# Tokenizer attention: half of the weight spread moved from TensorE to SP-queue DMA, with a smaller pixel-halving buffer

A Trainium2 kernel in raw Bass, reviewed for correctness before it was run.

## The reference

~~~python
import numpy as np
import jax
import jax.numpy as jnp
def _softmax(x, axis=-1):
    return jax.nn.softmax(x, axis=axis)
def _gelu(x):
    return jax.nn.gelu(x, approximate=True)
def _silu(x):
    return jax.nn.silu(x)
def _sigmoid(x):
    return jax.nn.sigmoid(x)
def _layernorm(x, axis=-1, eps=1e-05):
    m = jnp.mean(x, axis=axis, keepdims=True)
    v = jnp.var(x, axis=axis, keepdims=True)
    return (x - m) / jnp.sqrt(v + eps)
def _scatter_add(tgt, idx, src, axis=0):
    return tgt.at[idx].add(src)
def _segment_sum(src, seg, n):
    return jax.ops.segment_sum(src, seg, n)
kernel_name = 'mk_vit_tower_d1_tok_img256_r4_248e32'
def setup_inputs(seed: int=0):
    np.random.seed(seed)
    _w = jnp.asarray
    def _rec_inputs():
        import jax
        import jax.numpy as jnp
        _rk = jax.random.key(seed)
        x = -0.000125008 + 0.999885 * jax.random.normal(jax.random.fold_in(_rk, 1), (32, 64, 64, 64), jnp.float32)
        return x
    x = _rec_inputs()
    def _L0_tok_setup():
        import jax, jax.numpy as jnp
        import numpy as np
        B, C, H, W = (32, 64, 64, 64)
        STRIDE, HEADS = (4, 8)
        def _ln(x, w, b):
            mu = x.mean(-1, keepdims=True)
            var = ((x - mu) ** 2).mean(-1, keepdims=True)
            return (x - mu) * jax.lax.rsqrt(var + 1e-05) * w + b
        key = jax.random.key(seed)
        ks = jax.random.split(key, 4)
        return {'features': jax.random.normal(ks[0], (B, C, H, W), dtype=jnp.float32), 'ln_q_w': jnp.ones((C,), jnp.float32), 'ln_q_b': jnp.zeros((C,), jnp.float32), 'Wq': jax.random.normal(ks[1], (C, C), dtype=jnp.float32) * 0.02, 'ln_kv_w': jnp.ones((C,), jnp.float32), 'ln_kv_b': jnp.zeros((C,), jnp.float32), 'Wkv': jax.random.normal(ks[2], (2 * C, C), dtype=jnp.float32) * 0.02, 'proj_w': jax.random.normal(ks[3], (C, C), dtype=jnp.float32) * 0.02, 'proj_b': jnp.zeros((C,), jnp.float32), 'conv_stride': STRIDE, 'num_heads': HEADS}
    _L0_tok_all = _L0_tok_setup()
    _L0_tok_in = {k: v for k, v in _L0_tok_all.items() if k in ('ln_q_w', 'ln_q_b', 'Wq', 'ln_kv_w', 'ln_kv_b', 'Wkv', 'proj_w', 'proj_b')}
    del _L0_tok_all
    def _L0_attn_setup():
        import jax, jax.numpy as jnp
        import numpy as np
        from jax import lax
        def _scan_combine(c1, c2):
            a1, b1 = c1
            a2, b2 = c2
            return (a1 * a2, a2 * b1 + b2)
        key = jax.random.key(seed)
        ks = jax.random.split(key, 6)
        B, L, Cin, N, Cout = (4, 1024, 64, 128, 64)
        s = 0.02
        return {'x': jax.random.normal(ks[0], (B, L, Cin), dtype=jnp.float32), 'Wx': jax.random.normal(ks[1], (Cin, N), dtype=jnp.float32) * s, 'bx': jnp.zeros((N,), dtype=jnp.float32), 'Wbc': jax.random.normal(ks[2], (Cin, 2 * N), dtype=jnp.float32) * s, 'bbc': jnp.zeros((2 * N,), dtype=jnp.float32), 'Wd': jax.random.normal(ks[3], (Cin, N), dtype=jnp.float32) * s, 'bd': jnp.zeros((N,), dtype=jnp.float32), 'Wy': jax.random.normal(ks[4], (N, Cout), dtype=jnp.float32) * s, 'by': jnp.zeros((Cout,), dtype=jnp.float32)}
    _L0_attn_all = _L0_attn_setup()
    _L0_attn_in = {k: v for k, v in _L0_attn_all.items() if k in ('Wx', 'bx', 'Wbc', 'bbc', 'Wd', 'bd', 'Wy', 'by')}
    del _L0_attn_all
    def _L0_ffn_setup():
        import jax, jax.numpy as jnp
        import numpy as np
        INPUT_WIDTH = 64
        DEPTH = 7
        OUTPUT_WIDTH = 64
        N_NODES = 2 ** (DEPTH + 1) - 1
        key = jax.random.key(seed)
        k_x, k_w1, k_w2 = jax.random.split(key, 3)
        init1 = 1.0 / np.sqrt(INPUT_WIDTH)
        x = jax.random.normal(k_x, (2, 256, INPUT_WIDTH), dtype=jnp.float32)
        w1s = jax.random.uniform(k_w1, (N_NODES, INPUT_WIDTH), jnp.float32, -init1, init1)
        b1s = jnp.zeros((N_NODES,), jnp.float32)
        w2s = jax.random.uniform(k_w2, (N_NODES, INPUT_WIDTH, OUTPUT_WIDTH), jnp.float32, -init1, init1)
        b2s = jnp.zeros((N_NODES, OUTPUT_WIDTH), jnp.float32)
        return {'x': x, 'w1s': w1s, 'b1s': b1s, 'w2s': w2s, 'b2s': b2s}
    _L0_ffn_all = _L0_ffn_setup()
    _L0_ffn_in = {k: v for k, v in _L0_ffn_all.items() if k in ('w1s', 'b1s', 'w2s', 'b2s')}
    del _L0_ffn_all
    return {'x': x, 'L0_tok_ln_q_w': _L0_tok_in['ln_q_w'], 'L0_tok_ln_q_b': _L0_tok_in['ln_q_b'], 'L0_tok_Wq': _L0_tok_in['Wq'], 'L0_tok_ln_kv_w': _L0_tok_in['ln_kv_w'], 'L0_tok_ln_kv_b': _L0_tok_in['ln_kv_b'], 'L0_tok_Wkv': _L0_tok_in['Wkv'], 'L0_tok_proj_w': _L0_tok_in['proj_w'], 'L0_tok_proj_b': _L0_tok_in['proj_b'], 'L0_attn_Wx': _L0_attn_in['Wx'], 'L0_attn_bx': _L0_attn_in['bx'], 'L0_attn_Wbc': _L0_attn_in['Wbc'], 'L0_attn_bbc': _L0_attn_in['bbc'], 'L0_attn_Wd': _L0_attn_in['Wd'], 'L0_attn_bd': _L0_attn_in['bd'], 'L0_attn_Wy': _L0_attn_in['Wy'], 'L0_attn_by': _L0_attn_in['by'], 'L0_ffn_w1s': _L0_ffn_in['w1s'], 'L0_ffn_b1s': _L0_ffn_in['b1s'], 'L0_ffn_w2s': _L0_ffn_in['w2s'], 'L0_ffn_b2s': _L0_ffn_in['b2s']}
def reference(x, L0_tok_ln_q_w, L0_tok_ln_q_b, L0_tok_Wq, L0_tok_ln_kv_w, L0_tok_ln_kv_b, L0_tok_Wkv, L0_tok_proj_w, L0_tok_proj_b, L0_attn_Wx, L0_attn_bx, L0_attn_Wbc, L0_attn_bbc, L0_attn_Wd, L0_attn_bd, L0_attn_Wy, L0_attn_by, L0_ffn_w1s, L0_ffn_b1s, L0_ffn_w2s, L0_ffn_b2s):
    import jax
    import jax.numpy as jnp
    def _L0_tok_ref(features, ln_q_w, ln_q_b, Wq, ln_kv_w, ln_kv_b, Wkv, proj_w, proj_b, conv_stride, num_heads):
        import jax, jax.numpy as jnp
        import numpy as np
        B, C, H, W = (32, 64, 64, 64)
        STRIDE, HEADS = (4, 8)
        def _ln(x, w, b):
            mu = x.mean(-1, keepdims=True)
            var = ((x - mu) ** 2).mean(-1, keepdims=True)
            return (x - mu) * jax.lax.rsqrt(var + 1e-05) * w + b
        s = conv_stride
        b, c, hh, ww = features.shape
        h, w = (hh // s, ww // s)
        hw, n, d = (h * w, s * s, c // num_heads)
        scale = c ** (-0.5)
        x = features.reshape(b, c, h, s, w, s)
        reduce_feats = x.mean((3, 5)).reshape(b, c, hw).transpose(0, 2, 1)
        unf = x.transpose(0, 1, 2, 4, 3, 5).reshape(b, c, hw, n).transpose(0, 2, 3, 1)
        q = _ln(reduce_feats, ln_q_w, ln_q_b) @ Wq.T
        q = q.reshape(b, hw, num_heads, d).transpose(0, 2, 1, 3)
        kv = _ln(unf, ln_kv_w, ln_kv_b) @ Wkv.T
        kv = kv.reshape(b, hw, n, 2, num_heads, d).transpose(3, 0, 4, 1, 2, 5)
        k, v = (kv[0], kv[1])
        attn = jax.nn.softmax(jnp.einsum('bhpd,bhpnd->bhpn', q * scale, k), axis=-1)
        aggre = jnp.einsum('bhpn,bhpnd->bhpd', attn, v)
        aggre = aggre.transpose(0, 2, 1, 3).reshape(b, hw, c)
        return reduce_feats + aggre @ proj_w.T + proj_b
    def _L0_attn_ref(x, Wx, bx, Wbc, bbc, Wd, bd, Wy, by):
        import jax, jax.numpy as jnp
        import numpy as np
        from jax import lax
        def _scan_combine(c1, c2):
            a1, b1 = c1
            a2, b2 = c2
            return (a1 * a2, a2 * b1 + b2)
        x_proj = x @ Wx + bx
        BC = x @ Wbc + bbc
        delta = x @ Wd + bd
        Bm, C = jnp.split(BC, 2, axis=-1)
        A_bar = jnp.exp(-jax.nn.softplus(delta))
        B_bar = (1.0 - A_bar) * Bm
        u = B_bar * x_proj
        _, h = lax.associative_scan(_scan_combine, (A_bar, u), axis=1)
        y = C * h
        return y @ Wy + by
    def _L0_ffn_ref(x, w1s, b1s, w2s, b2s):
        import jax, jax.numpy as jnp
        import numpy as np
        INPUT_WIDTH = 64
        DEPTH = 7
        OUTPUT_WIDTH = 64
        N_NODES = 2 ** (DEPTH + 1) - 1
        B, S, D = x.shape
        flat_x = x.reshape(B * S, D)
        T = flat_x.shape[0]
        current = jnp.zeros((T,), dtype=jnp.int32)
        all_nodes = []
        all_logits = []
        for _ in range(DEPTH + 1):
            all_nodes.append(current)
            score = jnp.einsum('td,td->t', flat_x, w1s[current]) + b1s[current]
            all_logits.append(score)
            choice = ((jnp.sign(score) + 1.0) / 2.0).astype(jnp.int32)
            current = current * 2 + choice + 1
        logits = jnp.stack(all_logits, axis=1)
        path_weights = jax.nn.gelu(jnp.abs(logits), approximate=False)
        out = jnp.zeros((T, OUTPUT_WIDTH), dtype=x.dtype)
        for i in range(DEPTH + 1):
            nodes_i = all_nodes[i]
            t_i = jnp.einsum('td,tdo->to', flat_x, w2s[nodes_i]) + b2s[nodes_i]
            out = out + t_i * path_weights[:, i][:, None]
        return out.reshape(B, S, OUTPUT_WIDTH)
    h = _L0_tok_ref(x, L0_tok_ln_q_w, L0_tok_ln_q_b, L0_tok_Wq, L0_tok_ln_kv_w, L0_tok_ln_kv_b, L0_tok_Wkv, L0_tok_proj_w, L0_tok_proj_b, 4, 8)
    h = h + _L0_attn_ref(_layernorm(h, axis=-1), L0_attn_Wx, L0_attn_bx, L0_attn_Wbc, L0_attn_bbc, L0_attn_Wd, L0_attn_bd, L0_attn_Wy, L0_attn_by)
    h = h + _L0_ffn_ref(_layernorm(h, axis=-1), L0_ffn_w1s, L0_ffn_b1s, L0_ffn_w2s, L0_ffn_b2s)
    return h
_drawn_inputs = setup_inputs
def setup_inputs(seed=0):
    import zlib
    import numpy as np
    out = dict(_drawn_inputs(seed))
    spreads = {'L0_tok_ln_q_w': (1.0, 0.6),
     'L0_tok_ln_q_b': (0.0, 2.0),
     'L0_tok_ln_kv_w': (1.0, 0.2),
     'L0_tok_ln_kv_b': (0.0, 0.1),
     'L0_tok_proj_b': (0.0, 0.1),
     'L0_attn_bx': (0.0, 0.1),
     'L0_attn_bbc': (0.0, 0.1),
     'L0_attn_bd': (0.0, 0.8),
     'L0_attn_by': (0.0, 0.1),
     'L0_ffn_b1s': (0.0, 0.1),
     'L0_ffn_b2s': (0.0, 0.1)}
    factors = {'L0_attn_Wd': 3.392, 'L0_tok_Wq': 2.701}
    for name, (base, spread) in spreads.items():
        noise = np.random.default_rng([zlib.crc32(name.encode()), seed]).standard_normal(out[name].shape)
        drawn = base * np.exp(spread * noise) if base else spread * noise
        out[name] = jnp.asarray(drawn.astype(out[name].dtype))
    for name, factor in factors.items():
        out[name] = (out[name] * factor).astype(out[name].dtype)
    return out
~~~

## The kernel before

This version passed the check below.

Parts that the change does not touch are left out, as marked.

~~~python
import numpy as np
import concourse.bass as bass
from concourse import mybir
from contextlib import ExitStack
F32 = mybir.dt.float32
F32R = mybir.dt.float32r
ALU = mybir.AluOpType
ACT = mybir.ActivationFunctionType
AX = mybir.AxisListType
P = 128
B, C, HW = 32, 64, 64
S = 4
TH = HW // S
TOK = TH * TH
NP = S * S
HEADS = 8
HD = C // HEADS
PIX = HW * HW
TILES = B // 2
CH = 512
NCH = PIX // CH
ORDER = [0, 4, 2, 6, 1, 5, 3, 7]
EPS = 1e-5
NX = 3
N_ST = 128
DELTA_TOP = 80.0
BF16 = mybir.dt.bfloat16
def front(nc, ctx, banks, x):
    f = {}
    for slot, parts in ((1, (("w_p", (4, N_ST), F32), ("w_d", (2, N_ST), F32), ("w_y", (C,), F32), ("b_p", (5,), F32), ("top_d", (1,), F32), ("top", (1,), F32),
# ... lines 31 to 35 left out
                        (0, (("lg", (2, 8, 256), F32),))):
        at = 0
        for name, shape, dt in parts:
            n = int(np.prod(shape))
            words = n // 2 if dt == BF16 else n
            v = x[:, slot, at:at + words]
            at += words
            if dt == BF16:
                v = v.bitcast(BF16)
# ... lines 45 to 49 left out
    f["proj"] = banks.enter_context(nc.psum_tensor("s_proj", [P, 2, CH], F32))
    for n in ("delta", "ln2"):
        f["bank_" + n] = banks.enter_context(nc.psum_tensor("s_" + n, [P, CH], F32))
    for n in ("zeroed loaded negated parts mask centred2 squared2 var2 ln2 rstd2 norm2 proj_bx proj_c proj_d "
              "below_top exp_delta softplus decayed one_minus gated driven scanned gated_y").split():
        f["is_" + n] = ctx.enter_context(nc.semaphore("r_" + n))
    return f
FRONT_LOADS, ZEROED = 16 * 12, 5
def half(b):
    return slice(C * b, C * b + C)
def tokenizer(nc, ctx, A, h1, avg, cen, x, f):
    def sb(name, shape, dt=F32):
        return ctx.enter_context(nc.sbuf_tensor(name, shape, dt))
    def bank(name):
        return ctx.enter_context(nc.psum_tensor(name, [P, CH], F32))
    def sem(name):
        return ctx.enter_context(nc.semaphore(name))
    x_v = A["x"].rearrange("(t b) c h w -> t (b c) (h w)", b=2)
    x_sq = sb("x_sq", [P, NCH, CH])
    v_sb = sb("v_sb", [P, 2, NCH, CH])
    qk = sb("qk", [P, NCH, CH])
    va = sb("va", [P, NCH, CH])
    half_px = sb("half_px", [P, TH, 2, HW])
    quarter_px = sb("quarter_px", [P, TH, HW])
    pre1 = sb("pre1", [P, 1024])
    pre2 = sb("pre2", [P, TH, HW])
    pre3 = sb("pre3", [P, TOK, 2])
    pre4 = sb("pre4", [P, TOK])
    msq = sb("msq", [P, CH])
    rkv = sb("rkv", [P, CH])
    a_sb = sb("a_sb", [P, CH])
    mx = sb("mx", [P, 2 * TH])
    sm = sb("sm", [P, 2 * TH])
    rc = sb("rc", [P, 2 * TH])
    q4 = sb("q4", [P, 2, TH, HW])
    rs2 = sb("rs2", [P, 2 * TOK])
    rq = sb("rq", [P, TOK])
    qs = sb("qs", [P, TOK])
    w_ld = sb("w_ld", [P, 4, P])
    w_sc = sb("w_sc", [P, 3, P])
    w_kv = sb("w_kv", [P, 2, P])
    w_out = sb("w_out", [P, P])
    gq = sb("gq", [P, P])
    vec = sb("vec", [P, 8])
    avg_px = sb("avg_px", [P, P])
    sel = sb("sel", [P, 2, 32])
    msel = sb("msel", [P, 2, 32])
    e_f = va[:, 0:2, :].rearrange("p a (b m) -> p (a b) m", m=P)
    e_sw = sb("e_sw", [P, NCH, P])
    eps = sb("eps", [P, 1])
    b_k = [f["proj"][:, i, :] for i in range(2)]
    b_v = [f["bank_delta"], f["bank_ln2"]]
    b_a = ctx.enter_context(nc.psum_tensor("b_a", [P, 2, CH], F32))
    b_s, b_x = bank("b_s"), bank("b_x")
    x_in = [sem(f"x_in{i}") for i in range(NX)]
    names = (
        "px_halved px_quartered pooled pooled_squared pooled_biased q_moments q_mean_sq q_var q_ln q_rstd q_product "
        "q_scaled q_ready squared moments square_sums kv_mean_sq kv_var kv_clamped kv_ln kv_rstd kv_product v_copied "
        "qk_ready scores scores_scaled scores_max scores_shifted exps exp_sum exp_recip exps_scaled weights "
        "a_spread va_ready halved quartered paired folded attn_out h1_ready")
    done = {n: sem(n) for n in names.split()}
    LOADS, CENTRED, MASKS, FOLDED, SWAPPED = 16 * 6, 8, 31, 7, 9
    zeroed, loaded, masks, scaled, prod, folded, x_top, top_pooled = (sem(n) for n in
        ("w_zeroed", "w_loaded", "w_masks", "w_scaled", "w_prod", "w_folded", "x_top", "top_pooled"))
    TOP = PIX // 2
    block = ctx.enter_context(nc.Block(no_gpsimd_drain=True))
    @block.sync
    def _(sp):
        for b in range(2):
            sp.dma_start(vec[C * b:C * b + C, 0:5], A["tok_vectors"]).then_inc(loaded, 16)
        sp.wait_ge(zeroed, 3)
        for b in range(2):
            s = slice(C * b, C * b + C)
            o = slice(C * (1 - b), C * (1 - b) + C)
            w = A["tok_weights"].rearrange("c (k d) -> c k d", k=4)
            sp.dma_start(w_ld[s, :, s], w).then_inc(loaded, 16)
            sp.dma_start(w_out[o, s], w[:, 3, :]).then_inc(loaded, 16)
        sp.wait_ge(x_in[0], 16)
        for t in range(1, NX):
            sp.dma_start(x[:, t, :], x_v[t, :, :]).then_inc(x_in[t], 16)
    @block.gpsimd
    def _(pool):
# ... lines 132 to 151 left out
        for e in range(2):
            v = sel[:, e, 16 * e:16 * e + 16]
            step(g.memset(v, 1.0))
            band(v, 0.0, 0, [[-HD, 16]], 1, HD - 1, [[HD, 16]], -1)
        step(g.memset(msel[:, :, :], 0.0))
        for e in range(2):
# ... lines 158 to 161 left out
        step(g.memset(e_f[:, :, :], 1.0))
        band(e_f[:, :, :], 0.0, 0, [[16 * HD, NCH], [1, P]], -HD, HD - 1, [[-16 * HD, NCH], [-1, P]], HD)
    @block.vector
    def _(v):
# ... lines 166 to 168 left out
        def pool_half(h):
            nc.vector.tensor_reduce(rs2[:, 128 * h:128 * h + 128].rearrange("p (h w) -> p h w", w=TH),
                                    x[:, 0, TOP * h:TOP * h + TOP].rearrange("p (h s w u) -> p h w s u", s=S, w=TH, u=S),
                                    AX.XY, ALU.add).then_inc(done["pooled"] if h else top_pooled, 1)
        v.wait_ge(loaded, LOADS)
        v.wait_ge(masks, CENTRED)
# ... lines 175 to 200 left out
        nc.tensor.matmul(b_k[1][:, 0:1], w_ld[:, 0, :], vec[:, 1:2], start=True, stop=True)
        nc.tensor.matmul(b_k[1][:, 1:2], w_ld[:, 2, :], vec[:, 3:4], start=True, stop=True).then_inc(prod, 1)
        pe.wait_ge(folded, 6)
        nc.tensor.matmul(b_v[0][:, 0:1], w_ld[:, 3, :], vec[:, 6:7], start=True, stop=True).then_inc(prod, 1)
    def live(t):
        return 0 <= t < TILES
    def px(t, j, s=slice(0, P)):
        return x[s, t % NX, CH * j:CH * j + CH]
    LO, HI = slice(0, C), slice(C, P)
    def slot_free(eng, tile):
        eng.wait_ge(done["kv_product"], NCH * (tile + 1))
        eng.wait_ge(done["moments"], tile + 1)
        eng.wait_ge(done["squared"], 4 * (tile + 1))
        eng.wait_ge(done["px_halved"], 2 * tile)
    b_p2, b_d, b_l2 = f["proj"], f["bank_delta"], f["bank_ln2"]
    two = lambda a: a.rearrange("p (b t) -> p b t", b=2)
    @block.sync
    def _(sp):
        for t in range(NX, TILES):
            sp.wait_ge(done["kv_product"], NCH * (t - NX + 1))
            sp.wait_ge(done["moments"], t - NX + 1)
            sp.wait_ge(done["squared"], 4 * (t - NX + 1))
            sp.wait_ge(done["pooled"], t - NX + 1)
            sp.dma_start(x[:, t % NX, :], x_v[t, :, :]).then_inc(x_in[t % NX], 16)
        loaded = f["is_loaded"]
        slot_free(sp, TILES - 3)
        w = A["scan_weights"].rearrange("c (k n) -> c k n", k=4)
        for b in range(2):
            sp.dma_start(f["w_p"][half(b), :, :], w).then_inc(loaded, 16)
        sp.dma_start(f["b_p"][:, 0:4], A["scan_biases"]).then_inc(loaded, 16)
        for b in range(2):
            sp.dma_start(f["b_p"][half(b), 4:5], A["L0_attn_by"].rearrange("(c o) -> c o", o=1)).then_inc(loaded, 16)
        sp.dma_start(f["w_y"][:, :], A["L0_attn_Wy"]).then_inc(loaded, 16)
        sp.wait_ge(f["is_zeroed"], ZEROED)
        slot_free(sp, TILES - 2)
        for b in range(2):
            sp.dma_start(f["w_d"][half(b), b, :], w[:, 3, :]).then_inc(loaded, 16)
        for b in range(2):
            sp.dma_start(f["b1"][C * b:C * b + 3, 0:NODES], A["b1r"].broadcast_to([3, NODES])).then_inc(loaded, 16)
            sp.dma_start(f["w1"][half(b), 0:NODES], A["w1T"]).then_inc(loaded, 16)
    @block.scalar
    def _(act):
        a = nc.scalar
        def square(t, part):
            if not live(t):
                return
            if part == 0:
                act.wait_ge(x_in[t % NX], 16 * (t // NX + 1))
                if t > 0:
                    act.wait_ge(done["square_sums"], t)
            a.activation(x_sq[:, 2 * part:2 * part + 2, :], x[:, t % NX, 1024 * part:1024 * part + 1024].rearrange("p (j n) -> p j n", n=CH),
                         ACT.Square).then_inc(done["squared"], 1)
        def pool_square(t):
# ... lines 254 to 281 left out
        def q_final(t):
# ... lines 283 to 287 left out
            a.activation(q4[:, t % 2, :, :].rearrange("p h (w s) -> p (h w) s", s=S),
                         qs[:, :].rearrange("p (n s) -> p n s", s=1).broadcast_to([P, TOK, S]),
                         ACT.Identity, bias=vec[:, 5:6]).then_inc(done["q_ready"], 1)
        def kv_mean(t):
# ... lines 292 to 312 left out
        def copy_v(t, n):
# ... lines 314 to 316 left out
            if t > 1:
                act.wait_ge(done["va_ready"], 4 * (t - 2) + n // 2 + 1)
            a.activation(v_sb[:, t % 2, n, :], b_v[n % 2][:, :], ACT.Copy).then_inc(done["v_copied"], 1)
        def softmax_exp(t):
            if not live(t):
# ... lines 322 to 329 left out
        act.wait_ge(folded, FOLDED)
        for t in range(TILES + 2):
            kv_ln(t - 2)
            q_ln(t - 1)
# ... lines 334 to 374 left out
        a.activation(f["om"][:, 0, :], f["decay"][:, 0, :], ACT.Identity, scale=-1.0, bias=1.0).then_inc(f["is_one_minus"], 1)
        act.wait_ge(f["is_var2"], 2)
        act.wait_ge(f["is_norm2"], 1)
        a.activation(r2[:, :], b_l2[:, TOK:2 * TOK], ACT.Ln, bias=eps2[:, :]).then_inc(f["is_ln2"], 1)
        act.wait_ge(f["is_ln2"], 2)
        a.activation(r2[:, :], r2[:, :], ACT.Exp, scale=-0.5).then_inc(f["is_rstd2"], 1)
        act.wait_ge(f["is_centred2"], 3)
        a.activation(sq2[:, :], b_l2[:, 0:TOK], ACT.Square).then_inc(f["is_squared2"], 1)
    @block.gpsimd
    def _(pool):
        g = nc.gpsimd
        H2 = TH // 2
        def halve(t, h):
            if not 0 < t < TILES:
                return
            pool.wait_ge(x_in[t % NX], 16 * (t // NX + 1))
            v = x[:, t % NX, :].rearrange("p (h s w) -> p h s w", s=S, w=HW)
            s = slice(H2 * h, H2 * h + H2)
            if t > 1:
                pool.wait_ge(done["px_quartered"], 2 * (t - 2) + h + 1)
            g.tensor_tensor(half_px[:, s, :, :], v[:, s, 0:2, :], v[:, s, 2:4, :], ALU.add).then_inc(done["px_halved"], 1)
        def quarter(t, h):
            if not 0 < t < TILES:
                return
            s = slice(H2 * h, H2 * h + H2)
            pool.wait_ge(done["px_halved"], 2 * t + h - 1)
            if t > 1:
                pool.wait_ge(done["pooled"], t)
            g.tensor_tensor(quarter_px[:, s, :], half_px[:, s, 0, :], half_px[:, s, 1, :], ALU.add).then_inc(done["px_quartered"], 1)
        def fold_rows(t, e):
            if not live(t):
                return
            pool.wait_ge(done["va_ready"], 4 * t + 2 * e + 2)
            v = va[:, 4 * e:4 * e + 4, :].rearrange("p j (h s w) -> p (j h) s w", s=S, w=HW)
            p1 = pre1[:, :].rearrange("p (g s w) -> p g s w", s=2, w=HW)
            if t > 0 or e > 0:
                pool.wait_ge(done["quartered"], 2 * t + e)
            g.tensor_tensor(p1, v[:, :, 0:2, :], v[:, :, 2:4, :], ALU.add).then_inc(done["halved"], 1)
        def fold_row(t, e):
            if not live(t):
                return
            pool.wait_ge(done["halved"], 2 * t + e + 1)
            if t > 0:
                pool.wait_ge(done["paired"], t)
            dst = pre2[:, :, :].rearrange("p (j e h) w -> p j e h w", e=2, h=2)[:, :, e, :, :]
            p1 = pre1[:, :].rearrange("p (j h s w) -> p j h s w", h=2, s=2, w=HW)
            g.tensor_tensor(dst, p1[:, :, :, 0, :], p1[:, :, :, 1, :], ALU.add).then_inc(done["quartered"], 1)
        def fold_pairs(t):
# ... lines 423 to 436 left out
        def part_masks():
            part_on, mask = f["part_on"], f["is_mask"]
            slot_free(pool, TILES - 3)
            g.memset(part_on[:, :], 0.0).then_inc(mask, 1)
            for b in range(2):
                pool.wait_ge(mask, b + 1)
                g.affine_select(out=part_on[:, :], in_=part_on[:, :], compare_op=ALU.not_equal, fill=1.0, base=-C * b, pattern=[[-1, 3]], channel_multiplier=1).then_inc(mask, 1)
        for t in range(TILES + 4):
            if t == TILES + 1:
                part_masks()
            halve(t, 0)
# ... lines 448 to 457 left out
    def _(v):
        d = nc.vector
        def slot(n):
            return 4 * (n // 4) + ORDER[n] // 2
        def pool_last(t):
            if not 0 < t < TILES:
                return
            v.wait_ge(done["px_quartered"], 2 * t)
            v.wait_ge(done["pooled_biased"], t)
            v.wait_ge(done["pooled_squared"], t)
            v.wait_ge(done["q_product"], t)
            d.tensor_reduce(rs2[:, 0:TOK], quarter_px[:, :, :].rearrange("p h (w u) -> p (h w) u", u=S), AX.X, ALU.add).then_inc(done["pooled"], 1)
        def qk_mul(t, n):
            if not live(t):
                return
            j = ORDER[n]
            if n == 0:
                v.wait_ge(done["q_ready"], t + 1)
            v.wait_ge(done["kv_product"], NCH * t + n + 1)
            if n % 4 == 0 and t > 0:
                v.wait_ge(done["scores"], 2 * (t - 1) + n // 4 + 1)
            d.tensor_tensor(qk[:, slot(n), :].rearrange("p (h s w) -> p h s w", s=S, w=HW),
                            b_k[n % 2][:, :].rearrange("p (h s w) -> p h s w", s=S, w=HW),
                            q4[:, t % 2, 2 * j:2 * j + 2, :].rearrange("p h (o w) -> p h o w", o=1).broadcast_to([P, 2, S, HW]),
                            ALU.mult).then_inc(done["qk_ready"], 1)
        def va_mul(t, i):
            if not live(t):
                return
            n = 2 * i
            v.wait_ge(done["a_spread"], 4 * t + i + 1)
            if t == 0 and n == 0:
                v.wait_ge(folded, SWAPPED)
            if n == 0:
                v.wait_ge(done["v_copied"], NCH * (t + 1))
            if n % 4 == 0 and t > 0:
                v.wait_ge(done["halved"], 2 * (t - 1) + n // 4 + 1)
            at = slot(n)
            d.tensor_tensor(va[:, at:at + 3:2, :], b_a[:, :, :], v_sb[:, t % 2, n:n + 2, :], ALU.mult).then_inc(done["va_ready"], 1)
        def kv_var(t):
            if not live(t):
                return
            v.wait_ge(done["kv_mean_sq"], t + 1)
            v.wait_ge(done["square_sums"], t + 1)
            if t > 0:
                v.wait_ge(done["exps_scaled"], t)
            d.tensor_tensor(rkv[:, :], b_x[:, :], msq[:, :], ALU.subtract).then_inc(done["kv_var"], 1)
        hs = lambda a, h: a[:, 256 * h:256 * h + 256].rearrange("p (s w u) -> p s w u", s=S, u=S)
        hb = lambda a, h: a[:, TH * h:TH * h + TH].rearrange("p (a w u) -> p a w u", a=1, u=1).broadcast_to([P, S, TH, S])
        def scale_scores(t):
            if not live(t):
                return
            v.wait_ge(done["scores"], 2 * t + 2)
            v.wait_ge(done["kv_rstd"], t + 1)
            d.tensor_tensor(b_s[:, :], b_s[:, :], rkv[:, :], ALU.mult).then_inc(done["scores_scaled"], 1)
        def scores_max(t):
            if not live(t):
                return
            v.wait_ge(done["scores_scaled"], t + 1)
            d.tensor_reduce(mx[:, :].rearrange("p (h w) -> p h w", w=TH),
                            b_s[:, :].rearrange("p (h s w u) -> p h w s u", h=2, s=S, u=S), AX.XY, ALU.max).then_inc(done["scores_max"], 1)
        def shift_scores(t):
# ... lines 519 to 523 left out
        def sum_exps(t):
            if not live(t):
                return
            v.wait_ge(done["exps"], t + 1)
            d.tensor_reduce(sm[:, :].rearrange("p (h w) -> p h w", w=TH),
                            b_s[:, :].rearrange("p (h s w u) -> p h w s u", h=2, s=S, u=S), AX.XY, ALU.add).then_inc(done["exp_sum"], 1)
        def scale_exps(t):
            if not live(t):
                return
            v.wait_ge(done["exp_sum"], t + 1)
            d.tensor_tensor(b_s[:, :], b_s[:, :], rkv[:, :], ALU.mult).then_inc(done["exps_scaled"], 1)
        def recip(t):
            if not live(t):
                return
            v.wait_ge(done["exp_sum"], t + 1)
            d.reciprocal(rc[:, :], sm[:, :]).then_inc(done["exp_recip"], 1)
        def weigh(t):
            if not live(t):
                return
            v.wait_ge(done["exps_scaled"], t + 1)
            v.wait_ge(done["exp_recip"], t + 1)
            if t > 0:
                v.wait_ge(done["a_spread"], 4 * t)
            for h in range(2):
                d.tensor_tensor(hs(a_sb, h), hs(b_s, h), hb(rc, h), ALU.mult).then_inc(done["weights"], 1)
        def q_var(t):
            if not live(t):
                return
            v.wait_ge(done["q_mean_sq"], t + 1)
            d.scalar_tensor_tensor(rq[:, :], rq[:, :], -1.0, b_x[:, TOK:2 * TOK], ALU.mult, ALU.add).then_inc(done["q_var"], 1)
        def q_scale(t):
            if not live(t):
                return
            v.wait_ge(done["q_rstd"], t + 1)
            v.wait_ge(done["q_product"], t + 1)
            if t > 0:
                v.wait_ge(done["q_ready"], t)
            d.tensor_tensor(qs[:, :], b_x[:, 0:TOK], rq[:, :], ALU.mult).then_inc(done["q_scaled"], 1)
        def finish(t):
            if not live(t):
                return
# ... lines 565 to 568 left out
        def zero_front():
            zeroed = f["is_zeroed"]
            slot_free(v, TILES - 2)
            d.memset(f["w_d"][:, :, :], 0.0).then_inc(zeroed, 1)
            d.memset(f["b1"][:, :], 0.0).then_inc(zeroed, 1)
# ... lines 574 to 603 left out
        def scan_first():
# ... lines 605 to 617 left out
            d.scalar_tensor_tensor(two(y[:, :]), b_p2[:, :, 0:TOK], b_p[:, 2:3], two(states[:, :]), ALU.add, ALU.mult).then_inc(f["is_gated_y"], 1)
        for t in range(TILES + 4):
            first = t == TILES + 2
            qk_mul(t - 2, 5)
            va_mul(t - 3, 0)
# ... lines 623 to 650 left out
            kv_var(t - 1)
            if t == TILES:
                zero_front()
            if first:
# ... lines 655 to 657 left out
    def _(pe):
        mm = nc.tensor.matmul
        def kv(t, n):
            if not live(t):
                return
            j, i = ORDER[n], n % 2
            if n == 0:
                pe.wait_ge(x_in[t % NX], 16 * (t // NX + 1))
                if t == 0:
                    pe.wait_ge(x_top, 16)
            m = NCH * t + n
            if m > 1:
                pe.wait_ge(done["qk_ready"], m - 1)
                pe.wait_ge(done["v_copied"], m - 1)
            mm(b_k[i][LO, :], w_kv[LO, 0, LO], px(t, j, LO), start=True, stop=True)
            mm(b_v[i][HI, :], w_kv[LO, 1, LO], px(t, j, LO), start=True, stop=True)
            mm(b_v[i][LO, :], w_kv[HI, 1, HI], px(t, j, HI), start=True, stop=True)
            mm(b_k[i][HI, :], w_kv[HI, 0, HI], px(t, j, HI), start=True, stop=True).then_inc(done["kv_product"], 1)
        def spread(t, i):
            if not live(t):
                return
            if i == 0:
                pe.wait_ge(done["weights"], 2 * t + 2)
            m = 4 * t + i
            if m == 0:
                pe.wait_ge(folded, SWAPPED)
            if m > 0:
                pe.wait_ge(done["va_ready"], m)
            lo, hi = ORDER[2 * i], ORDER[2 * i + 1]
            mm(b_a[LO, 0, :], e_sw[LO, lo, LO], a_sb[LO, :], start=True, stop=True)
            mm(b_a[HI, 0, :], e_sw[LO, lo, HI], a_sb[LO, :], start=True, stop=True)
            mm(b_a[LO, 1, :], e_sw[HI, hi, LO], a_sb[HI, :], start=True, stop=True)
            mm(b_a[HI, 1, :], e_sw[HI, hi, HI], a_sb[HI, :], start=True, stop=True).then_inc(done["a_spread"], 1)
        def scores(t, e):
            if not live(t):
                return
            pe.wait_ge(done["qk_ready"], NCH * t + 4 * e + 4)
            if e == 0 and t > 0:
                pe.wait_ge(done["weights"], 2 * t)
            for c in range(4):
                i = mm(b_s[32 * c:32 * c + 32, :], sel[:, e, :], qk[:, 4 * e + c, :], start=e == 0, stop=e == 1)
            i.then_inc(done["scores"], 1)
        def mean(t):
            if not live(t):
                return
            pe.wait_ge(done["q_scaled"], t + 1)
# ... lines 704 to 736 left out
        def out_mm(t):
            if not live(t):
                return
            pe.wait_ge(done["folded"], t + 1)
            if t + 3 < TILES:
                pe.wait_ge(done["kv_mean_sq"], t + 4)
            else:
                pe.wait_ge(done["kv_var"], TILES)
                pe.wait_ge(done["h1_ready"], t)
            mm(b_x[LO, 0:TOK], w_out[HI, LO], pre4[HI, :], start=True, stop=True)
            mm(b_x[HI, 0:TOK], w_out[LO, HI], pre4[LO, :], start=True, stop=True).then_inc(done["attn_out"], 1)
        def centre_first(i):
            if i > 0:
                pe.wait_ge(f["is_norm2"], i)
            else:
                pe.wait_ge(done["v_copied"], NCH * TILES)
                pe.wait_ge(done["h1_ready"], 3)
            mm(b_l2[:, 0:TOK], cen[:, :], h1[:, TOK * i:TOK * i + TOK], start=True, stop=True).then_inc(f["is_centred2"], 1)
# ... lines 755 to 757 left out
        def delta_first(i):
            if i == 0:
                pe.wait_ge(f["is_loaded"], FRONT_LOADS)
            else:
                pe.wait_ge(f["is_below_top"], i)
            pe.wait_ge(f["is_norm2"], i + 1)
# ... lines 764 to 766 left out
        def inputs_first():
            pe.wait_ge(done["qk_ready"], NCH * TILES)
            pe.wait_ge(f["is_norm2"], 1)
            for at, kind in ((0, 1), (TOK, 0)):
                for b in range(2):
                    j = mm(b_p2[:, b, at:at + TOK], f["w_p"][half(b), kind, :], f["xn2"][half(b), 0, :], start=True, stop=True)
            j.then_inc(f["is_proj_bx"], 1)
        def outputs_first():
# ... lines 775 to 777 left out
            j.then_inc(f["is_proj_c"], 1)
        for t in range(TILES + 4):
            kv(t - 1, 1)
            mean(t - 1)
            kv(t - 1, 2)
            if t == TILES + 2:
                delta_first(0)
            spread(t - 3, 3)
            kv(t - 1, 3)
            out_mm(t - 4)
            if t == TILES + 1:
                centre_first(0)
            if t == TILES + 2:
                centre_first(1)
                inputs_first()
# ... lines 793 to 799 left out
            kv(t - 1, 5)
            spread(t - 2, 0)
            if t == TILES + 1:
                variance_first(0)
            kv(t - 1, 6)
            q_moments(t)
            kv(t - 1, 7)
            spread(t - 2, 1)
            kv(t, 0)
            scores(t - 1, 1)
            q_mm(t)
            spread(t - 2, 2)
I32 = mybir.dt.int32
U32 = mybir.dt.uint32
NODES = 255
LEVELS = 8
NT = TILES * 4
ROW = 144
UNITS = 12
GRP = 32
BLK = 128
TOKENS = B * TOK
NBLK = (TOKENS + GRP * (BLK - 1)) // BLK
NBLK += -NBLK % 8
X0, P0, H0, ID0 = 0, 64, 76, 140
KT = 7
REG = TOKENS // BLK + 1
SPARE = GRP * REG
CHN, QC = TILES // 2, 8
EARLY_CHUNKS = CHN - 2
EARLY = 16
LATE = NBLK - EARLY
def scan_and_route(nc, ctx, banks, A, h1, avg, cen, f, wt, gid, row0, ident, rows_d):
    def sb(name, shape, dt=F32):
        return ctx.enter_context(nc.sbuf_tensor("r_" + name, shape, dt))
    def sem(name):
        return ctx.enter_context(nc.semaphore("r_" + name))
# ... lines 837 to 858 left out
    def bank(name, n=1):
        return banks.enter_context(nc.psum_tensor("s_" + name, [P, n, CH], F32))
    b_p2, b_d, b_l2, b_g = f["proj"], f["bank_delta"], f["bank_ln2"], bank("logits", 2)
    b_l3, b_t = (bank(n)[:, 0, :] for n in ("ln3", "turn"))
    consts, filled, table, wt_ready = (sem(n) for n in "consts filled table wt_ready".split())
    parts, centred2, squared2, var2, ln2, rstd2, norm2, proj_bx, proj_c, proj_d = (f["is_" + n] for n in
        "parts centred2 squared2 var2 ln2 rstd2 norm2 proj_bx proj_c proj_d".split())
    below_top, exp_delta, softplus, decayed, one_minus, gated, driven, scanned, gated_y = (f["is_" + n] for n in
        "below_top exp_delta softplus decayed one_minus gated driven scanned gated_y".split())
    centred3, squared3, var3, ln3, rstd3, norm3 = (sem(n + "3") for n in "centred squared var ln rstd norm".split())
    y_out, h2_ready = sem("y_out"), sem("h2_ready")
    h_rows, h_kept, x_rows, x_kept, logits, logits_kept = (sem(n) for n in "h_rows h_kept x_rows x_kept logits logits_kept".split())
    chosen, magnitudes, grouped, hot_ready, ranked, ranks_used, rank_hot, slotted, slots_ready, weights, steps, tables_ready = (sem(n) for n in
        "chosen magnitudes grouped hot_ready ranked ranks_used rank_hot slotted slots_ready weights steps tables_ready".split())
    table_part, table_sum = sem("table_part"), sem("table_sum")
    COUNTED, FLOORED, LEADS, ENDED = (1, 5), (2, 6), 7, (4, 10)
    COLUMN, SUMMED, ROWS_READY = (1, 4), (2, 5), (3, 6)
    scattered = [sem(f"scattered{q}") for q in range(2)]
    block = ctx.enter_context(nc.Block(no_gpsimd_drain=True))
    CONST_LN, CONST_ROUTE, CONST_ALL, CONST_TABLE = 2, 9, 13, 21
    COUNT, ENDS, LEAD = (slice(448 + i, 449 + i) for i in range(3))
# ... lines 880 to 883 left out
    def _(sp):
# ... lines 885 to 893 left out
        for l in range(6):
# ... lines 895 to 900 left out
            for v in range(cn):
                ld(wt[half(side), v * r:(v + 1) * r, k, :], w2[:, n0 + v:n0 + v + 1, :].broadcast_to([C, r, C]))
        for side in range(2):
            ld(wt[half(side), :, 3, :], w2[:, 63:127, :].rearrange("d (g u) o -> d g u o", u=2)[:, :, side, :])
# ... lines 905 to 907 left out
        for l in range(6):
# ... lines 909 to 911 left out
            ld(wt[q:q + 1, :, 6, :].rearrange("q (v r) o -> q v r o", r=r),
               b2[n0:n0 + cn, :].rearrange("(q v r) o -> q v r o", q=1, r=1).broadcast_to([1, cn, r, C]))
        for l, per in ((6, 2), (7, 4)):
            n0, cn = 2 ** l - 1, 2 ** l
            for u in range(per):
                q = P0 - 16 + (6 if l == 6 else 8) + u
                ld(wt[q:q + 1, :, 6, :], b2[n0:n0 + cn, :].rearrange("(q g u) o -> q g u o", q=1, u=per)[:, :, u, :])
        sp.wait_ge(filled, 16)
        heads = rows_d[0:SPARE * BLK, :].rearrange("(g r) c -> g (r c)", g=GRP)
        pads = spare[0:BLK - 1, :].rearrange("(o r) c -> o (r c)", o=1)
        sp.dma_start(heads[:, 0:(BLK - 1) * ROW], pads.broadcast_to([GRP, (BLK - 1) * ROW])).then_inc(filled, 16)
        sp.wait_ge(filled, 32)
        table_loads[0] = n
    @block.gpsimd
    def _(pool):
# ... lines 927 to 957 left out
        def done(ins):
            ins.then_inc(weights, 1)
            m[0] += 1
            return ins
        def path_weights(c):
# ... lines 963 to 971 left out
            done(g.tensor_tensor(right[:, :], pw[:, q, :, 1], bits[:, q, 5, :], ALU.mult))
            pool.wait_ge(weights, m[0])
            done(g.tensor_tensor(u(0), pw[:, q, :, 0], u(1), ALU.subtract))
            done(g.tensor_tensor(left[:, :], pw[:, q, :, 1], right[:, :], ALU.subtract))
            done(g.tensor_tensor(u(5), right[:, :], bits[:, q, 6, :], ALU.mult))
            pool.wait_ge(weights, m[0])
            done(g.tensor_tensor(u(4), right[:, :], u(5), ALU.subtract))
            done(g.tensor_tensor(u(3), left[:, :], bits[:, q, 6, :], ALU.mult))
            pool.wait_ge(weights, m[0])
            done(g.tensor_tensor(u(2), left[:, :], u(3), ALU.subtract))
            pool.wait_ge(weights, m[0])
        def scatter(c, k):
            if not live(c):
# ... lines 985 to 1011 left out
    def _(act):
# ... lines 1013 to 1093 left out
        def recip_std3(c, k):
# ... lines 1095 to 1097 left out
            a.activation(r3[:, :], r3[:, :], ACT.Exp, scale=-0.5).then_inc(rstd3, 1)
        def turned_rows(c, k, at):
            return pay[:, c % 2, 4 * k:4 * k + 4, at:at + C].rearrange("p (b f) c -> p f b c", b=2)
        def keep_h(c, k):
# ... lines 1102 to 1122 left out
        def path_mags(c):
# ... lines 1124 to 1127 left out
            if c > 1:
                act.wait_ge(scattered[c % 2], 16 * QC * (c // 2))
                act.wait_ge(weights, 9 * (c - 1))
            a.activation(pay[:, q, :, P0:P0 + 6], lg[:, q, :, 0:6], ACT.Abs).then_inc(magnitudes, 1)
            a.activation(pw[:, q, :, :], lg[:, q, :, 6:8], ACT.Abs).then_inc(magnitudes, 1)
# ... lines 1133 to 1169 left out
    def _(v):
# ... lines 1171 to 1231 left out
        def choose_top(c):
# ... lines 1233 to 1235 left out
            if c > 1:
                v.wait_ge(weights, 9 * (c - 1))
            level(c, 0)
        def choose_rest(c):
# ... lines 1240 to 1243 left out
        def one_hot(c):
# ... lines 1245 to 1253 left out
            d.tensor_tensor(hot[:, 0:QC, :], grp[:, :].rearrange("p (n o) -> p n o", o=1).broadcast_to([P, QC, GRP]),
                            group_no[:, :].rearrange("p (o g) -> p o g", o=1).broadcast_to([P, QC, GRP]), ALU.is_equal).then_inc(hot_ready, 1)
        def slots(c):
            if not live(c):
# ... lines 1258 to 1260 left out
            d.tensor_tensor(rank[:, :, :], b_t[:, 0:QC * GRP].rearrange("p (n g) -> p n g", g=GRP),
                            base[:, q, :].rearrange("p (o g) -> p o g", o=1).broadcast_to([P, QC, GRP]), ALU.add).then_inc(ranks_used, 1)
            d.tensor_tensor(base[:, 1 - q, :], b_t[:, QC * GRP:(QC + 1) * GRP], base[:, q, :], ALU.add).then_inc(ranks_used, 1)
            v.wait_ge(ranks_used, 2 * c + 2)
# ... lines 1265 to 1531 left out
def mix_blocks(nc, ctx, block, routed, wt, gid, row0, ident, rows_d, out_d):
    def sb(name, shape, dt=F32):
        return ctx.enter_context(nc.sbuf_tensor(name, shape, dt))
    def sem(name):
        return ctx.enter_context(nc.semaphore(name))
    ROWS, RING = 16, 4
    PAIRS, TURN = NBLK // 2, ROWS // 2
    TURNS, PEELED = NBLK // ROWS, 2
# ... lines 1540 to 1587 left out
    def _(v):
        d = nc.vector
        def step(k, j):
            m = TURN * k + j
            for h in range(2):
                if there(m):
# ... lines 1594 to 1598 left out
                    d.tensor_tensor(xs[:, i % RING, :, :], rows[:, i, X0:X0 + C].rearrange("p (o c) -> p o c", o=1).broadcast_to([P, UNITS, C]),
                                    rows[:, i, P0:P0 + UNITS].rearrange("p (u o) -> p u o", o=1).broadcast_to([P, UNITS, C]), ALU.mult).then_inc(scaled, 1)
                if there(m - 1):
                    b, i = 2 * m - 2 + h, (2 * j - 2 + h) % ROWS
# ... lines 1603 to 1715 left out
def program(nc, A, out):
    rows_d = nc.dram_tensor("rows_by_group", ((SPARE + 1) * BLK, ROW), F32, kind="Internal").ap()
    with ExitStack() as top:
        h1, avg, cen = (top.enter_context(nc.sbuf_tensor(n, [P, w], F32)) for n, w in (("h1", TILES * TOK), ("avg", P), ("cen", P)))
        x = top.enter_context(nc.sbuf_tensor("x_px", [P, NX, PIX], F32))
# ... lines 1721 to 1724 left out
        wt = top.enter_context(nc.sbuf_tensor("wt", [P, GRP, KT, C], F32))
        gid, row0 = (top.enter_context(nc.sbuf_tensor(n, [1, P], I32)) for n in ("gid", "row0"))
        ident = top.enter_context(nc.sbuf_tensor("ident", [P, P], F32))
# ... lines 1728 to 1735 left out
_INS = ["x", "L0_attn_Wy", "L0_attn_by", "L0_ffn_b2s"]
def kernel(**inputs):
# ... lines 1738 to 1749 left out
    A = {n: nc.dram_tensor("in_" + n, a.shape, mybir.dt.from_np(a.dtype), kind="ExternalInput").ap() for n, a in arrays.items()}
    out = nc.dram_tensor("out", (TOKENS, C), F32, kind="ExternalOutput").ap()
# ... lines 1752 to 1755 left out
~~~

## The change

The tokenizer repeats each head's attention weights over that head's eight channels before multiplying by V. This version leaves the first two chunk pairs of each tile to the one-hot matmuls into `b_a`. DMA broadcasts from `a_sb` into a new SBUF buffer `a_far` produce the other two pairs, which takes load off TensorE and the PSUM handoff. The last tile keeps all four pairs on TensorE, tile loads are interleaved with the broadcasts on the SP queue, and `half_px` shrinks to one half-tile to make room.

~~~diff
--- before.py
+++ after.py
@@ -68,17 +68,18 @@
     x_sq = sb("x_sq", [P, NCH, CH])
     v_sb = sb("v_sb", [P, 2, NCH, CH])
     qk = sb("qk", [P, NCH, CH])
     va = sb("va", [P, NCH, CH])
-    half_px = sb("half_px", [P, TH, 2, HW])
+    half_px = sb("half_px", [P, TH // 2, 2, HW])
     quarter_px = sb("quarter_px", [P, TH, HW])
     pre1 = sb("pre1", [P, 1024])
     pre2 = sb("pre2", [P, TH, HW])
     pre3 = sb("pre3", [P, TOK, 2])
     pre4 = sb("pre4", [P, TOK])
     msq = sb("msq", [P, CH])
     rkv = sb("rkv", [P, CH])
     a_sb = sb("a_sb", [P, CH])
+    a_far = sb("a_far", [P, 2, 2, CH])
     mx = sb("mx", [P, 2 * TH])
     sm = sb("sm", [P, 2 * TH])
     rc = sb("rc", [P, 2 * TH])
     q4 = sb("q4", [P, 2, TH, HW])
@@ -107,8 +108,11 @@
         "q_scaled q_ready squared moments square_sums kv_mean_sq kv_var kv_clamped kv_ln kv_rstd kv_product v_copied "
         "qk_ready scores scores_scaled scores_max scores_shifted exps exp_sum exp_recip exps_scaled weights "
         "a_spread va_ready halved quartered paired folded attn_out h1_ready")
     done = {n: sem(n) for n in names.split()}
+    far_in = [sem(f"far_in{i}") for i in range(2)]
+    def near(t):
+        return 4 if t == TILES - 1 else 2
     LOADS, CENTRED, MASKS, FOLDED, SWAPPED = 16 * 6, 8, 31, 7, 9
     zeroed, loaded, masks, scaled, prod, folded, x_top, top_pooled = (sem(n) for n in
         ("w_zeroed", "w_loaded", "w_masks", "w_scaled", "w_prod", "w_folded", "x_top", "top_pooled"))
     TOP = PIX // 2
@@ -215,14 +219,29 @@
     b_p2, b_d, b_l2 = f["proj"], f["bank_delta"], f["bank_ln2"]
     two = lambda a: a.rearrange("p (b t) -> p b t", b=2)
     @block.sync
     def _(sp):
-        for t in range(NX, TILES):
+        def next_tile(t):
+            if not live(t):
+                return
             sp.wait_ge(done["kv_product"], NCH * (t - NX + 1))
             sp.wait_ge(done["moments"], t - NX + 1)
             sp.wait_ge(done["squared"], 4 * (t - NX + 1))
             sp.wait_ge(done["pooled"], t - NX + 1)
             sp.dma_start(x[:, t % NX, :], x_v[t, :, :]).then_inc(x_in[t % NX], 16)
+        def spread_far(t, i):
+            if t > 0:
+                sp.wait_ge(done["va_ready"], 4 * (t - 1) + 3 + i)
+            for e in range(2):
+                j = ORDER[4 + 2 * i + e]
+                sp.dma_start(a_far[:, i, e, :],
+                             a_sb[16 * j:16 * j + 16, :].rearrange("q (o n) -> q o n", o=1).broadcast_to([16, HD, CH])).then_inc(far_in[i], 16)
+        next_tile(NX)
+        for t in range(TILES - 1):
+            sp.wait_ge(done["weights"], 2 * t + 2)
+            for i in range(2):
+                spread_far(t, i)
+            next_tile(t + NX + 1)
         loaded = f["is_loaded"]
         slot_free(sp, TILES - 3)
         w = A["scan_weights"].rearrange("c (k n) -> c k n", k=4)
         for b in range(2):
@@ -389,19 +408,19 @@
                 return
             pool.wait_ge(x_in[t % NX], 16 * (t // NX + 1))
             v = x[:, t % NX, :].rearrange("p (h s w) -> p h s w", s=S, w=HW)
             s = slice(H2 * h, H2 * h + H2)
-            if t > 1:
-                pool.wait_ge(done["px_quartered"], 2 * (t - 2) + h + 1)
-            g.tensor_tensor(half_px[:, s, :, :], v[:, s, 0:2, :], v[:, s, 2:4, :], ALU.add).then_inc(done["px_halved"], 1)
+            if 2 * (t - 1) + h > 0:
+                pool.wait_ge(done["px_quartered"], 2 * (t - 1) + h)
+            g.tensor_tensor(half_px[:, :, :, :], v[:, s, 0:2, :], v[:, s, 2:4, :], ALU.add).then_inc(done["px_halved"], 1)
         def quarter(t, h):
             if not 0 < t < TILES:
                 return
             s = slice(H2 * h, H2 * h + H2)
             pool.wait_ge(done["px_halved"], 2 * t + h - 1)
             if t > 1:
                 pool.wait_ge(done["pooled"], t)
-            g.tensor_tensor(quarter_px[:, s, :], half_px[:, s, 0, :], half_px[:, s, 1, :], ALU.add).then_inc(done["px_quartered"], 1)
+            g.tensor_tensor(quarter_px[:, s, :], half_px[:, :, 0, :], half_px[:, :, 1, :], ALU.add).then_inc(done["px_quartered"], 1)
         def fold_rows(t, e):
             if not live(t):
                 return
             pool.wait_ge(done["va_ready"], 4 * t + 2 * e + 2)
@@ -483,17 +502,21 @@
         def va_mul(t, i):
             if not live(t):
                 return
             n = 2 * i
-            v.wait_ge(done["a_spread"], 4 * t + i + 1)
+            if i < near(t):
+                v.wait_ge(done["a_spread"], 2 * t + i + 1)
+            else:
+                v.wait_ge(far_in[i - 2], 32 * (t + 1))
             if t == 0 and n == 0:
                 v.wait_ge(folded, SWAPPED)
             if n == 0:
                 v.wait_ge(done["v_copied"], NCH * (t + 1))
             if n % 4 == 0 and t > 0:
                 v.wait_ge(done["halved"], 2 * (t - 1) + n // 4 + 1)
             at = slot(n)
-            d.tensor_tensor(va[:, at:at + 3:2, :], b_a[:, :, :], v_sb[:, t % 2, n:n + 2, :], ALU.mult).then_inc(done["va_ready"], 1)
+            spread = b_a[:, :, :] if i < near(t) else a_far[:, i - 2, :, :]
+            d.tensor_tensor(va[:, at:at + 3:2, :], spread, v_sb[:, t % 2, n:n + 2, :], ALU.mult).then_inc(done["va_ready"], 1)
         def kv_var(t):
             if not live(t):
                 return
             v.wait_ge(done["kv_mean_sq"], t + 1)
@@ -542,9 +565,11 @@
                 return
             v.wait_ge(done["exps_scaled"], t + 1)
             v.wait_ge(done["exp_recip"], t + 1)
             if t > 0:
-                v.wait_ge(done["a_spread"], 4 * t)
+                v.wait_ge(done["a_spread"], 2 * t)
+                for i in range(2):
+                    v.wait_ge(far_in[i], 32 * t)
             for h in range(2):
                 d.tensor_tensor(hs(a_sb, h), hs(b_s, h), hb(rc, h), ALU.mult).then_inc(done["weights"], 1)
         def q_var(t):
             if not live(t):
@@ -673,17 +698,18 @@
             mm(b_v[i][HI, :], w_kv[LO, 1, LO], px(t, j, LO), start=True, stop=True)
             mm(b_v[i][LO, :], w_kv[HI, 1, HI], px(t, j, HI), start=True, stop=True)
             mm(b_k[i][HI, :], w_kv[HI, 0, HI], px(t, j, HI), start=True, stop=True).then_inc(done["kv_product"], 1)
         def spread(t, i):
-            if not live(t):
+            if not live(t) or i >= near(t):
                 return
             if i == 0:
                 pe.wait_ge(done["weights"], 2 * t + 2)
-            m = 4 * t + i
-            if m == 0:
+            if t == 0 and i == 0:
                 pe.wait_ge(folded, SWAPPED)
-            if m > 0:
-                pe.wait_ge(done["va_ready"], m)
+            if i > 0:
+                pe.wait_ge(done["va_ready"], 4 * t + i)
+            elif t > 0:
+                pe.wait_ge(done["va_ready"], 4 * t - 2)
             lo, hi = ORDER[2 * i], ORDER[2 * i + 1]
             mm(b_a[LO, 0, :], e_sw[LO, lo, LO], a_sb[LO, :], start=True, stop=True)
             mm(b_a[HI, 0, :], e_sw[LO, lo, HI], a_sb[LO, :], start=True, stop=True)
             mm(b_a[LO, 1, :], e_sw[HI, hi, LO], a_sb[HI, :], start=True, stop=True)
~~~

## The check

The check is the build for the chip, then a run in the instruction-level simulator with its race detector on. The run must end, and the outputs must be finite and agree with the reference within bounds. The ways it can end:

A. it passes
B. a data race: two accesses to the same memory (SBUF, PSUM or DRAM) that nothing orders, a PSUM bank conflict among them
C. a semaphore race: a wait that different increments can meet, or an increment or clear that is not ordered with a wait and can change what the wait sees
D. deadlock or hang: instructions wait on each other for ever, whether the build finds the cycle, the simulator stops, or the run times out
E. NaN or inf turns up in an output or on the way
F. wrong values: finite, but they differ from the reference by more than the check allows
G. a read of memory that was never written or still holds another tile's data, or an access out of bounds
H. the build refuses the kernel: no space, an operand or instruction that the hardware rules do not allow, or a check of the builder such as low-precision accumulation
I. the chip stops the program with an error

## The review, before the run

**Layout of the far spread (least trusted).** Scores use unswapped K: `b_k[i][LO, :]` comes from `px(t, j, LO)`. `sel` maps channels 8m..8m+7 to column m, so m=0..7 is batch 0 and m=8..15 is batch 1.

`slot(n)` puts chunk j on partitions 16j..16j+15 of `b_s`, and `weigh` keeps those partitions. So `a_sb[16j+m]` holds chunk j for (batch, head) m.

V is stored with its halves exchanged: `mm(b_v[i][HI, :], w_kv[LO, 1, LO], px(t, j, LO)...)` puts batch 0 on partitions 64..127. `copy_v` keeps that, and `out_mm` undoes it with `w_out[HI, LO], pre4[HI, :]`. The matmul spread must therefore put batch 0's weights on HI. `e_f` is unswapped, and the name `e_sw` with `SWAPPED = FOLDED + 2` fits two half copies that exchange its columns.

The DMA source is `a_sb[16 * j:16 * j + 16, :]`, broadcast to [16, 8, 512] and written to `a_far[:, i, e, :]`. Destination partition p receives row 16j + p//8, so batch 0 lands on 0..63. `va_mul` then multiplies batch 1's V by batch 0's weights, and the reverse on HI. Nothing in the diff exchanges the halves.

This hits chunks 1, 5, 3 and 7 (half the tokens) of tiles 0 to 14.

**Size of that error.** Score logits have a spread of about 0.06 (q≈1.06, k≈0.17, eight terms, scale 1/8), so weights are near 1/16 and the swap moves them by roughly 9%. That gives about 0.0006 in h and 0.002 after layernorm. It also flips the sign routing for roughly 0.2% of tokens, whose outputs then change by order 0.5. Only loose bounds would hide it.

**Semaphore counts.**
- `far_in[i]`: two DMAs of 16 per tile, waited as `32 * (t + 1)`. Tile t+1's pair starts only after `va_ready` 4t+3+i, so no wait can be met early.
- `a_spread`: 2 per tile and 4 on the last. The waits `2 * t + i + 1` (top value 34) and `2 * t` in `weigh` agree.
- `weigh(15)` waits `far_in` 480 = 32·15, which is what tiles 0..14 give.

**Reuse.**
- `a_sb`: SP waits `weights` 2t+2 before reading. `weigh` waits both `far_in` and `a_spread` before overwriting. Safe.
- `a_far`: rewritten after `va_ready` 4(t-1)+3+i, the exact reader. Safe.
- `b_a`: `spread(t, 0)` waits 4t-2, the last near `va_mul` of tile t-1. Later ones wait 4t+i. Safe.
- Chunk order: `ORDER[4 + 2 * i + e]` matches `v_sb` index n+e.

**SP order.** `next_tile(3)` and then `next_tile(t + 4)` cover tiles 3..15. Each waits for tile t+1 to leave its slot, which needs only earlier broadcasts. Tile t+4 is needed two iterations after `weigh(t)`. Front loads follow `spread_far(14)`. No cycle found.

**`half_px`.** `halve` waits for the preceding quarter, 2(t-1)+h. That is correct, but `quarter(t, 0)` must precede `halve(t, 1)` in the Pool queue, and that part of the loop is not shown. The opposite order would deadlock.

**Build.** `half_px` saves 4 KiB and `a_far` adds 8 KiB, for about 201 KiB visible in total. The Trainium skill's SBUF page gives about 208 KiB usable. The DMA pairs shapes [128,512] and [16,8,512] with equal element counts. The source's later dims stay inside one partition, so addressing is legal, but a strict shape check could refuse it.

**Numerics otherwise.** The copied weights are finite fp32, and no unwritten bytes are read.

A 10%, B 3%, C 2%, D 6%, E 1%, F 66%, G 1%, H 10%, I 1%.

Forecast: F.

## The result

The version gave wrong values.

~~~text
output 0 (32, 256, 64): relative error 6.174e-02 (under 2e-2 is asked for); farthest at (9, 105, 27): -3.1810736656188965 for 1.4091347455978394
~~~

## The repair

A later version passed the same check. Against the failing version:

~~~diff
--- before.py
+++ after.py
@@ -104,18 +104,19 @@
     b_s, b_x = bank("b_s"), bank("b_x")
     x_in = [sem(f"x_in{i}") for i in range(NX)]
     names = (
         "px_halved px_quartered pooled pooled_squared pooled_biased q_moments q_mean_sq q_var q_ln q_rstd q_product "
         "q_scaled q_ready squared moments square_sums kv_mean_sq kv_var kv_clamped kv_ln kv_rstd kv_product v_copied "
         "qk_ready scores scores_scaled scores_max scores_shifted exps exp_sum exp_recip exps_scaled weights "
         "a_spread va_ready halved quartered paired folded attn_out h1_ready")
     done = {n: sem(n) for n in names.split()}
     far_in = [sem(f"far_in{i}") for i in range(2)]
+    FAR_LOADS = 16 * 4
     def near(t):
         return 4 if t == TILES - 1 else 2
     LOADS, CENTRED, MASKS, FOLDED, SWAPPED = 16 * 6, 8, 31, 7, 9
     zeroed, loaded, masks, scaled, prod, folded, x_top, top_pooled = (sem(n) for n in
         ("w_zeroed", "w_loaded", "w_masks", "w_scaled", "w_prod", "w_folded", "x_top", "top_pooled"))
     TOP = PIX // 2
     block = ctx.enter_context(nc.Block(no_gpsimd_drain=True))
     @block.sync
     def _(sp):
@@ -227,20 +228,21 @@
             sp.wait_ge(done["moments"], t - NX + 1)
             sp.wait_ge(done["squared"], 4 * (t - NX + 1))
             sp.wait_ge(done["pooled"], t - NX + 1)
             sp.dma_start(x[:, t % NX, :], x_v[t, :, :]).then_inc(x_in[t % NX], 16)
         def spread_far(t, i):
             if t > 0:
                 sp.wait_ge(done["va_ready"], 4 * (t - 1) + 3 + i)
             for e in range(2):
                 j = ORDER[4 + 2 * i + e]
-                sp.dma_start(a_far[:, i, e, :],
-                             a_sb[16 * j:16 * j + 16, :].rearrange("q (o n) -> q o n", o=1).broadcast_to([16, HD, CH])).then_inc(far_in[i], 16)
+                for b in range(2):
+                    heads = a_sb[16 * j + HEADS * b:16 * j + HEADS * b + HEADS, :]
+                    sp.dma_start(a_far[half(1 - b), i, e, :], heads.rearrange("q (o n) -> q o n", o=1).broadcast_to([HEADS, HD, CH])).then_inc(far_in[i], 16)
         next_tile(NX)
         for t in range(TILES - 1):
             sp.wait_ge(done["weights"], 2 * t + 2)
             for i in range(2):
                 spread_far(t, i)
             next_tile(t + NX + 1)
         loaded = f["is_loaded"]
         slot_free(sp, TILES - 3)
         w = A["scan_weights"].rearrange("c (k n) -> c k n", k=4)
@@ -500,19 +502,19 @@
                             q4[:, t % 2, 2 * j:2 * j + 2, :].rearrange("p h (o w) -> p h o w", o=1).broadcast_to([P, 2, S, HW]),
                             ALU.mult).then_inc(done["qk_ready"], 1)
         def va_mul(t, i):
             if not live(t):
                 return
             n = 2 * i
             if i < near(t):
                 v.wait_ge(done["a_spread"], 2 * t + i + 1)
             else:
-                v.wait_ge(far_in[i - 2], 32 * (t + 1))
+                v.wait_ge(far_in[i - 2], FAR_LOADS * (t + 1))
             if t == 0 and n == 0:
                 v.wait_ge(folded, SWAPPED)
             if n == 0:
                 v.wait_ge(done["v_copied"], NCH * (t + 1))
             if n % 4 == 0 and t > 0:
                 v.wait_ge(done["halved"], 2 * (t - 1) + n // 4 + 1)
             at = slot(n)
             spread = b_a[:, :, :] if i < near(t) else a_far[:, i - 2, :, :]
             d.tensor_tensor(va[:, at:at + 3:2, :], spread, v_sb[:, t % 2, n:n + 2, :], ALU.mult).then_inc(done["va_ready"], 1)
@@ -562,19 +564,19 @@
             d.reciprocal(rc[:, :], sm[:, :]).then_inc(done["exp_recip"], 1)
         def weigh(t):
             if not live(t):
                 return
             v.wait_ge(done["exps_scaled"], t + 1)
             v.wait_ge(done["exp_recip"], t + 1)
             if t > 0:
                 v.wait_ge(done["a_spread"], 2 * t)
                 for i in range(2):
-                    v.wait_ge(far_in[i], 32 * t)
+                    v.wait_ge(far_in[i], FAR_LOADS * t)
             for h in range(2):
                 d.tensor_tensor(hs(a_sb, h), hs(b_s, h), hb(rc, h), ALU.mult).then_inc(done["weights"], 1)
         def q_var(t):
             if not live(t):
                 return
             v.wait_ge(done["q_mean_sq"], t + 1)
             d.scalar_tensor_tensor(rq[:, :], rq[:, :], -1.0, b_x[:, TOK:2 * TOK], ALU.mult, ALU.add).then_inc(done["q_var"], 1)
         def q_scale(t):
             if not live(t):
~~~

## Which parts matter

Each of these was run through the same check:

- only the part of the repair at lines 113 to 113 (from `def near(t):`) of the failing version: gave wrong values, as before
- only the part of the repair at lines 236 to 237 (from `sp.dma_start(a_far[:, i, e, :],`) of the failing version: failed with a semaphore race ("SemaphoreRace: DVE (I-1903) waits for semaphore $167 far_in0 >= 32, which can be met by SP (I-174) (incremented it to 16), SP (I-175) (incremented it to 32) and also by SP (I-176) (incremented it to 48), SP (I-177) (incremented it to 64): on hardware the wait may pass after either.")
- the repair without its part at lines 236 to 237 (from `sp.dma_start(a_far[:, i, e, :],`) of the failing version: deadlocked ("DeadlockException: Deadlock detected! / simulate(): machine quiescent with 9 timeline(s) still parked — deadlock: /   core 0 I-1309: parked on SemWait { wait: SyncWait { sync_type: semaphore, id: 160, ant_name: Some("va_ready"), wait_mode: sem_ge_imm, wait_value: Some(4), wait_reg: None }, receive_overhead_ns: 8 }")
- the repair without its part at lines 509 to 509 (from `v.wait_ge(far_in[i - 2], 32 * (t + 1))`) of the failing version: failed with a semaphore race ("SemaphoreRace: DVE (I-1903) waits for semaphore $167 far_in0 >= 32, which can be met by SP (I-174) (incremented it to 16), SP (I-175) (incremented it to 32) and also by SP (I-176) (incremented it to 48), SP (I-177) (incremented it to 64): on hardware the wait may pass after either.")
- the repair without its part at lines 571 to 571 (from `v.wait_ge(far_in[i], 32 * t)`) of the failing version: passed the check

## Why

**The fault.** The cause is the one DMA per chunk in `spread_far`: `sp.dma_start(a_far[:, i, e, :],` with the source `a_sb[16 * j:16 * j + 16, :]` broadcast to `[16, HD, CH]`. Sixteen rows, each repeated eight times, fill 128 partitions in order. Partition p therefore receives row 16j + p//8.

Rows 16j to 16j+7 carry the heads of the tile's first image, and rows 16j+8 to 16j+15 those of the second. The first image's weights land on partitions 0 to 63.

V does not lie that way. `mm(b_v[i][HI, :], w_kv[LO, 1, LO], px(t, j, LO)...)` writes the first image's V to the upper half, and the `LO` line does the reverse. `copy_v` keeps that layout, and `w_out[HI, LO], pre4[HI, :]` undoes it only after the fold. `va_mul` with `a_far[:, i - 2, :, :]` so multiplies each image's V by the other image's weights.

This affects `ORDER[4:]`, chunks 1, 5, 3 and 7, of tiles 0 to 14. The numbers stay finite and every wait is met, so only the comparison objects. The farthest element fits: image 9 is the second image of tile 4, and token 105 is in token row 6, hence in chunk 3. That is consistent but no proof, because the scan carries errors to later tokens.

**The repair.** The lines at 236 to 237 are the cure. They send eight rows per image, with destination `a_far[half(1 - b), i, e, :]`, which exchanges the halves. Each tile and `i` now has four DMAs, 64 increments in place of 32.

- **Line 113** only defines `FAR_LOADS`. Alone it left the wrong values.
- **Line 509** must follow the new count. Without it, and equally with only 236 to 237, the wait `far_in0 >= 32` can be met before all four DMAs have landed. Only `va_mul(0, 2)` waits for 32 on `far_in0` in the run that keeps the rest of the repair, since `weigh` then waits for 64t.
- **Line 571** is not needed to pass: the repair without it passed. This fits the far `va_mul` calls of tile t-1 standing before `weigh(t)` in the Vector queue, with their stronger wait. That order is in lines left out.

**The deadlock run.** The repair without 236 to 237 waits for 64 while a tile gives 32.

- On Vector, `va_mul(0, 2)` stands third among tile 0's `va_mul` calls and waits for `far_in[0]` to reach 64.
- On SP, `spread_far(0, 0)` has brought it to 32. The next 32 come from `spread_far(1, 0)`, which stands behind SP's wait for `weights` to reach 4 and itself waits for `va_ready` to reach 4·0+3 = 3.
- That third increment is `va_mul(0, 2)` itself, and `weigh(1)`, which would bring `weights` to 4, also waits for `far_in[0]` to reach 64, so none proceeds.

The printed waiter wants `va_ready` 4. Pool's `fold_rows(0, 1)` waits for 4·0+2·1+2 = 4, but the tool line does not name the engine.

The `half_px` change, `near(t)` and the tile-load order on SP are untouched by the repair, which passes with them in place; `near(t)` only decides which pairs take the faulty path.

**Not settled.** No run shows intermediate values. How much of the 6.174e-02 comes from changed FFN routing and how much from attention directly is open.

## On a chip

Yes: the DMA moves exactly the bytes the code names, and the multiply uses them, so a chip would give the same wrong result with no error raised. This rests on the code; no chip run is shown.

## The review in hindsight

The review named the cause and the letter. The deciding step was to write down the partition map of both operands of one multiply: "Destination partition p receives row 16j + p//8, so batch 0 lands on 0..63", set against V's "puts batch 0 on partitions 64..127". The shown `mm(b_v...)` and `w_out` lines give V's side, and the `b_k`, `sel`, `slot` and `scores` lines give that of the weights. The argument from the name `e_sw` was only support, since its construction is left out.

Two estimates can be set against the result. It said that the outputs of rerouted tokens "change by order 0.5", while the farthest element is off by about 4.6; that is a maximum, and no run shows whether that token was rerouted. It also kept 10% for a refused build, partly over the [128,512] against [16,8,512] shapes. The build accepted them, and the repair uses the same form of copy with [8,8,512].

Its `far_in` and `half_px` suspicions were rightly closed or left low: the version ran to its end.

## What to carry to other kernels

When one path of a computation moves from a matmul with a selector matrix to a plain copy, write out which partition receives which source row and compare it with the other operand. A selector can hide a permutation that the copy does not make. When a repair changes the number of DMAs on a semaphore, recount every wait on it: here too small a wait in `va_mul` was a semaphore race, and waits that were too large were a deadlock.
